# A change to a kernel

A Trainium2 kernel in raw Bass. Each change is traced through the code before it is run; then its result is given, and at the end why.

## The inputs

From the reference program:

~~~python
kernel_name = 'mk_decoder_preln_d2_seqx_r4_f83c89'
~~~

The reference program's inputs, by name, type and shape:

~~~text
x: float32 [16, 256, 256]
ctx_1024: float32 [16, 77, 256]
L0_attn_Wq_w: float32 [256, 256]
L0_attn_Wq_b: float32 [256]
L0_attn_Wk_w: float32 [256, 256]
L0_attn_Wk_b: float32 [256]
L0_attn_Wv_w: float32 [256, 256]
L0_attn_Wv_b: float32 [256]
L0_attn_convq_w: float32 [256, 256, 3]
L0_attn_convq_b: float32 [256]
L0_attn_convk_w: float32 [256, 256, 3]
L0_attn_convk_b: float32 [256]
L0_attn_qproj_w: float32 [256, 512]
L0_attn_qproj_b: float32 [256]
L0_attn_kproj_w: float32 [256, 512]
L0_attn_kproj_b: float32 [256]
L0_attn_tau1_w: float32 [512, 1, 3]
L0_attn_tau1_b: float32 [512]
L0_attn_tau2_w: float32 [16, 512, 1]
L0_attn_tau2_b: float32 [16]
L0_attn_del1_w: float32 [512, 1, 3]
L0_attn_del1_b: float32 [512]
L0_attn_del2_w: float32 [16, 512, 1]
L0_attn_del2_b: float32 [16]
L0_attn_out_w: float32 [256, 256]
L0_attn_out_b: float32 [256]
L0_xattn_Wq: float32 [256, 256]
L0_xattn_bq: float32 [256]
L0_xattn_Wk: float32 [256, 256]
L0_xattn_bk: float32 [256]
L0_xattn_Wv: float32 [256, 256]
L0_xattn_bv: float32 [256]
L0_xattn_Wp: float32 [256, 256]
L0_xattn_bp: float32 [256]
L0_ffn_W_router: float32 [8, 256]
L0_ffn_b_router: float32 [8]
L0_ffn_experts_inter: float32 [8, 256, 1024]
L0_ffn_experts_out: float32 [8, 1024, 256]
L1_attn_Wq: float32 [256, 256]
L1_attn_Wk: float32 [256, 256]
L1_attn_Wv: float32 [256, 256]
L1_attn_Wo: float32 [256, 256]
L1_xattn_w_cq: float32 [256]
L1_xattn_b_cq: float32 []
L1_xattn_w_c: float32 [256]
L1_xattn_b_c: float32 []
L1_xattn_w_q: float32 [256]
L1_xattn_b_q: float32 []
L1_xattn_W_l: float32 [256, 1024]
L1_xattn_b_l: float32 [256]
L1_ffn_gate_query: float32 [16, 256]
L1_ffn_log_temp: float32 []
L1_ffn_w1: float32 [16, 256, 1024]
L1_ffn_b1: float32 [16, 1024]
L1_ffn_w2: float32 [16, 1024, 256]
L1_ffn_b2: float32 [16, 256]
~~~

## The kernel

This version passes the check below. Parts that the changes do not touch are left out, as marked.

~~~python
from contextlib import ExitStack
import numpy as np
import concourse.bass as bass
from concourse import mybir
F32 = mybir.dt.float32
F16 = mybir.dt.float16
U32 = mybir.dt.uint32
ALU = mybir.AluOpType
ACT = mybir.ActivationFunctionType
AX = mybir.AxisListType
P = 128
B, S, D = 16, 256, 256
NT = S // P
TILES = B * NT
KT = D // P
H, DH = 16, 16
HP = H // 2
CTX = 77
TAPS = 3
# ... lines 20 to 62 left out
        self.before, self.now = before, now
        self.after = None if now is None else now + 1
    def count(self, each, done):
        return self.now * each if done == each else self.before * each + done
# ... lines 67 to 70 left out
def stagger(eng, twins, front, half):
# ... lines 72 to 75 left out
    first, second, last = (Turn(n, n + 1) for n in (0, 1, B // 2 - 1))
# ... lines 77 to 83 left out
def stagger_ahead(eng, twins, front, half):
    def both(this, after, w_before):
        half(twins[0], this, twins[1], this, w_before, after)
        if after:
            half(twins[1], this, twins[0], after, this, after)
    first, second, last = (Turn(n, n + 1) for n in (0, 1, B // 2 - 1))
    front(twins[0], first, second)
    both(first, second, None)
    with eng.Fori(1, B // 2 - 1) as i:
        this = Turn(i, eng.snap(i + 1))
# ... lines 94 to 99 stand in the diff
    for n, (a, b) in enumerate(((0, 0), (0, 1), (1, 0))):
        mm = pe.matmul(out, left[a], right[b], start=first and n == 0, stop=last and n == 2)
    return mm
def tiles(t, n=NT):
    return t.rearrange("p (n w) -> p n w", n=n)
def const_table():
# ... lines 106 to 119 left out
    half = DH // 2
# ... lines 121 to 127 left out
    c["count"] = np.tile(i, (P, 1))
# ... lines 129 to 132 left out
def columns(names_widths):
    at, out = 0, {}
# ... lines 135 to 143 left out
COL_AT, COL_COLS = columns([
# ... lines 145 to 153 left out
def attention_weights(nc, mem, dram):
    with ExitStack() as ctx:
# ... lines 156 to 160 left out
        banks = mem.banks
# ... lines 162 to 170 left out
        def part(fold, half, tap):
            return fold[:, (half * TAPS + tap) * D:(half * TAPS + tap + 1) * D]
        with nc.Block() as block:
            @block.scalar
            def _(act):
# ... lines 176 to 184 left out
                act.activation(mem.w_v[0][:, :], mem.w("a_v"), ACT.Copy).then_inc(sig["w_v_high"], 1)
            @block.sync
            def _(sp):
                sp.dma_start(raw[:, 0:WA_COLS // 2], dram["wa"][:, 0:WA_COLS // 2]).then_inc(sig["q_loaded"], 16)
                sp.dma_start(mem.consts[:, :], dram["consts"]).then_inc(sig["small_loaded"], 16)
                sp.dma_start(mem.cols[:, :], dram["cols"]).then_inc(sig["small_loaded"], 16)
# ... lines 191 to 197 left out
            def _(pe):
                n = 0
                for s, (side, fold, bias) in enumerate(sides):
                    pe.wait_ge(sig[side + "_loaded"], 16)
# ... lines 202 to 307 left out
STACK = 64
# ... lines 309 to 342 left out
        ins = dve.tensor_scalar(tiles(out)[:, t, :], mem.x[:, bass.ds(b * W2 + t * D, D)],
                                mem.mean[:, col], mem.rstd[:, col], ALU.subtract, ALU.mult)
    return ins
def transpose_entry(pe, mem, out, src):
    for h in range(KT):
        for t in range(NT):
            ins = pe.transpose(out[:, (h * NT + t) * P:(h * NT + t + 1) * P],
                               tiles(src)[:, t, h * P:(h + 1) * P], mem.const("ident"))
    return ins
# ... lines 352 to 364 left out
        ins = dve.bn_stats(mem.stats[:, bass.ds((b * NT + t) * 6, 6)], mem.x[:, bass.ds(b * W2 + t * D, D)])
    return ins
def transpose_stack(pe, mem, out, stack, t):
    v = stack[:, :].rearrange("p (t c s) -> p t c s", t=NT, s=2 * STACK)
    o = out.bitcast(F16)
    for c in range(HP):
        ins = pe.transpose(o[:, c * P:(c + 1) * P], v[:, t, c, :], mem.ident16[:, :])
    return ins
def first_attention(nc, mem):
    with ExitStack() as ctx:
        sig = Signals(nc, ctx)
        folds = [[t[:, :].rearrange("p (h k o) -> p h k o", h=KT, k=TAPS) for t in parts]
# ... lines 377 to 379 left out
        dwc, dwb = COL_AT["dw"][0], COL_AT["dw_b"][0]
        def heads(a):
            return a.rearrange("p (h d) -> p h d", d=DH)
        def fp16_bank(bank):
            return bank.bitcast(F16).rearrange("p (c t) -> p c t", c=HP)
        probs = [ctx.enter_context(nc.sbuf_tensor(f"a_probs{i}", [P, 4 * S], F32)) for i in range(4)]
# ... lines 386 to 388 left out
        twins = []
        for p in range(2):
            def sb(name, cols, dt=F32):
                return ctx.enter_context(nc.sbuf_tensor(f"a_{name}{p}", [P, cols], dt))
            u = Twin(sig, p)
# ... lines 394 to 399 stand in the diff
            u.qf, u.kf, u.qs = sb("qf", W2), sb("kf", W2), sb("qs", W2)
            u.on, u.on_t = u.kf, u.qs
            u.td = sb("td", NT * 2 * H)
            u.nm = sb("nm", NT * H)
            u.q_t, u.k_t = sb("q_t", HP * S, F16), sb("k_t", HP * S, F16)
            u.rec = sb("rec", NT * H)
# ... lines 406 to 409 left out
            u.qst, u.kst = (t[:, :].rearrange("p (a c) -> p a c", c=STACK) for t in (u.q_stack, u.k_stack))
            u.v_v = mem.v_aug[p][:, :].rearrange("p (t h c) -> p t h c", t=NT, c=32)
            u.qt_v, u.kt_v = (t[:, :].rearrange("p (c t) -> p c t", t=S) for t in (u.q_t, u.k_t))
            u.td_v = u.td[:, :].rearrange("p (t s h) -> p t s h", t=NT, s=2)
            u.o_t_v = tiles(o_t[:, :], 4)
# ... lines 415 to 429 stand in the diff
                    for t in range(NT):
                        for h in range(KT):
                            mm = split_product(pe, u.high[:, t * D:(t + 1) * D],
# ... lines 433 to 454 stand in the diff
                                           u.dw_v[:, s * 4 + c, :], start=True, stop=True,
                                           tile_position=(0, 32 * c), skip_group_check=True)
                    mm.then_inc(u["td_parts_made"], 1)
                def sum_tau_delta(u, i):
                    pe.wait_ge(u["td_parts_ready"], i.now)
                    for t in range(NT):
                        for s in range(2):
                            mm = pe.matmul(u.low[:, (t * 2 + s) * H:(t * 2 + s + 1) * H],
# ... lines 463 to 499 stand in the diff
                    if c == 1 and w:
# ... lines 501 to 519 stand in the diff
                        for r in range(4):
                            c, p = 2 * g + r // 2, r % 2
                            mm = pe.matmul(bk[32 * r:32 * r + 32, 0:S], u.v_v[:, kt, 4 * g + r, :],
                                           probs[c % 4][:, (p * NT + kt) * S:(p * NT + kt + 1) * S],
                                           start=kt == 0, stop=kt == NT - 1, tile_position=(0, 32 * r),
                                           skip_group_check=True)
                    mm.then_inc(u["weighed"], 1)
                def turn_weighed(u, i):
                    now = i.now
                    for g in range(4):
                        pe.wait_ge(u[f"o_t_ready{g}"], now)
                    for t in range(NT):
                        for g in range(4):
# ... lines 533 to 540 stand in the diff
                    for t in range(NT):
                        for h in range(KT):
                            mm = pe.matmul(u.high[:, t * D:(t + 1) * D], u.on_t_v[:, h, t * P:(t + 1) * P],
# ... lines 544 to 595 stand in the diff
                    act.wait_ge(u["conv_done"], i.now)
                    act.activation(u.dw[:, :], u.dw[:, :], ACT.Gelu).then_inc(u["gelu_ready"], 1)
                def copy_td_parts(u, i):
                    act.wait_ge(u["td_parts_made"], i.now)
                    act.activation(u.td_parts[:, :], u.low, ACT.Copy).then_inc(u["td_parts_ready"], 1)
                def exp_td(u, i):
                    act.wait_ge(u["td_logits"], i.now)
                    act.activation(u.td[:, :], u.td[:, :], ACT.Exp, scale=-1.0).then_inc(u["td_exp"], 1)
                def high_queries(u, i):
                    act.wait_ge(u["qs_ready"], i.now)
                    act.wait_ge(u["q_again_made1"], i.before)
# ... lines 607 to 630 stand in the diff
                def front(w, j, v):
                    pad_x(w, j)
                    pad_x(twins[1], j)
                    gelu(w, j)
# ... lines 635 to 664 stand in the diff
                    pool.wait_ge(u["k_ready"], i.now)
                    pool.wait_ge(u["k_t_made1"], i.before)
# ... lines 667 to 671 left out
                def convolve(u, i, part):
                    if part == 0:
                        pool.wait_ge(u["x_pad_ready"], i.now)
                        pool.wait_ge(u["td_parts_made"], i.before)
                        settle(pool, sig)
                    for c in (2 * part, 2 * part + 1):
                        for k, to in enumerate((u.dw_v[:, c, :], tiles(taps[0][:, :])[:, c % 2, :],
                                                tiles(taps[1][:, :])[:, c % 2, :])):
# ... lines 680 to 687 stand in the diff
                    order.wait()
                    out = u.dw[:, 2 * part * S:2 * (part + 1) * S]
                    order.step(pool.tensor_tensor(out, out, taps[0][:, :], ALU.add))
                    order.wait()
                    if part == 3:
                        pool.sem_inc(u["conv_done"], 1)
                def front(w, j, v):
# ... lines 695 to 700 left out
                def half(u, i, w, j, w_before, v):
# ... lines 702 to 709 left out
            def _(dve):
                order = Order(dve, sig["dve_step"])
                def low_x(u, i):
                    dve.wait_ge(u["x_high"], i.now)
                    dve.wait_ge(u["v_made"], i.before)
                    dve.tensor_tensor(u.x_parts[1][:, :, 1:S + 1], u.xp[:, :, 1:S + 1], u.x_parts[0][:, :, 1:S + 1],
                                      ALU.subtract).then_inc(u["x_parts_ready"], 1)
                def norm(u, i):
                    dve.wait_ge(u["td_made"], i.before)
                    normalize(dve, mem, i.before * 2 + u.p, u.xn[:, :]).then_inc(u["xn_ready"], 1)
                def take_v(u, i):
                    dve.wait_ge(u["v_made"], i.now)
                    dve.wait_ge(u["weighed"], i.count(4, 0))
                    for t in range(NT):
                        ins = dve.tensor_tensor(u.v_v[:, t, :, 0:DH], heads(u.high[:, t * D:(t + 1) * D]),
# ... lines 725 to 735 stand in the diff
                        ins = dve.tensor_tensor(tiles(u.td[:, :])[:, t, :], u.low[:, t * 2 * H:(t + 1) * 2 * H],
                                                mem.row("a_td"), ALU.add)
                    order.step(ins)
                    order.wait()
                    dve.tensor_scalar(u.td[:, :], u.td[:, :], -85.0, None, ALU.max).then_inc(u["td_logits"], 1)
                def scale_queries(u, i):
# ... lines 742 to 746 left out
                    dve.wait_ge(u["q_ready"], i.now)
# ... lines 748 to 753 left out
                def stack_keys(u, i):
                    dve.wait_ge(u["k_hi"], i.now)
                    dve.tensor_tensor(u.kst[:, :, DH:2 * DH], heads(u.kf[:, :]), u.kst[:, :, 0:DH], ALU.subtract)
                    deltas = u.td_v[:, :, 1, :]
                    kd = u.k_stack[:, :].rearrange("p (t h c) -> p t h c", t=NT, c=STACK)
                    order.step(dve.tensor_copy(kd[:, :, :, C_DELTA], deltas))
                    order.wait()
                    dve.tensor_tensor(kd[:, :, :, C_DELTA + 1], deltas, kd[:, :, :, C_DELTA],
                                      ALU.subtract).then_inc(u["k_stack_ready"], 1)
                def stack_queries(u, i):
                    dve.wait_ge(u["q_hi"], i.now)
# ... lines 765 to 784 stand in the diff
                                      ALU.subtract).then_inc(u["neg_max_ready"], 1)
                def copy_again(u, i):
                    dve.wait_ge(u["q_again_made1"], i.now)
                    dve.tensor_copy(u.qt_v[:, :, P:2 * P], fp16_bank(u.low)).then_inc(u["q_again_ready1"], 1)
# ... lines 789 to 794 stand in the diff
                def front(w, j, v):
                    norm(w, j)
                    norm(twins[1], j)
                    low_x(w, j)
                    low_x(twins[1], j)
                    take_qk(w, j)
                    take_v(w, j)
                    take_td(w, j)
# ... lines 803 to 842 stand in the diff
        r = rec[:, t * H:(t + 1) * H]
# ... lines 844 to 851 left out
        ins = dve.tensor_tensor(tiles(on[:, :])[:, t, :].rearrange("p (h d) -> p h d", d=DH), o[:, :, 0:DH],
                                r.unsqueeze(2).to_broadcast([P, H, DH]), ALU.mult)
    ins.then_inc(u["on_ready"], 1)
def cross_attention(nc, mem, dram):
    with ExitStack() as ctx:
# ... lines 857 to 861 left out
        twins = []
        for p in range(2):
            def sb(name, cols, dt=F32):
                return ctx.enter_context(nc.sbuf_tensor(f"b_{name}{p}", [P, cols], dt))
            u = Twin(sig, p)
            u.bank = mem.banks[4 * p:4 * p + 4]
            u.xn, u.q = sb("xn", W2), sb("q", W2)
# ... lines 869 to 876 left out
        with nc.Block() as block:
# ... lines 878 to 885 left out
            def _(pe):
# ... lines 887 to 895 left out
                def pair(i, now, last):
                    for u in twins:
                        pe.wait_ge(u["xn_ready"], now)
                        pe.wait_ge(u["o_t_ready"], i)
                        transpose_entry(pe, mem, u.bank[1], u.xn[:, :]).then_inc(u["xn_transposed"], 1)
# ... lines 901 to 908 left out
                    for u in twins:
                        pe.wait_ge(u["k_ready"], now)
                        pe.wait_ge(u["v_ready"], now)
# ... lines 912 to 915 left out
                    for u in twins:
                        pe.wait_ge(u["q_ready"], now)
                        transpose_entry(pe, mem, u.bank[0], u.q[:, :]).then_inc(u["q_transposed"], 1)
                    for u in twins:
                        pe.wait_ge(u["q_t_ready"], now)
# ... lines 921 to 925 left out
                        mm.then_inc(u["weighed"], 1)
# ... lines 927 to 941 left out
            def _(act):
                act.preload_act_table(ACT.Exp)
                def exp_keys(i):
                    for u in twins:
                        act.wait_ge(u["k_shifted"], value(act, i + 1))
                        act.activation(u.k[0:CTX, :], u.k[0:CTX, :], ACT.Exp).then_inc(u["k_exp"], 1)
                def pair(i, now, last):
                    for u in twins:
                        act.wait_ge(u["xn_transposed"], now)
                        act.activation(u.xn_t[:, :], u.bank[1], ACT.Copy).then_inc(u["xn_t_ready"], 1)
# ... lines 952 to 1057 left out
def router_logits(nc, mem, dram, logits):
    R = 4
    with ExitStack() as ctx:
        sig = Signals(nc, ctx)
        xn, xn_t = ([ctx.enter_context(nc.sbuf_tensor(f"c_{n}{p}", [P, W2], F32)) for p in range(R)]
                    for n in ("xn", "xn_t"))
        bank, w_r, xt_v = mem.banks, tiles(mem.w("router"), KT), [tiles(t[:, :], KT) for t in xn_t]
# ... lines 1065 to 1134 left out
        bank = mem.banks
# ... lines 1136 to 1140 left out
        count = mem.const("count")
# ... lines 1142 to 1233 left out
def expert_blocks(nc, mem, dram, token):
    CT, HALF, IT = CAP0 // P, CAP0 // 2, F0 // P
# ... lines 1236 to 1239 left out
        def sb(name, cols, dt=F32):
# ... lines 1241 to 1249 left out
        bank = mem.banks
# ... lines 1251 to 1403 left out
        def fp16_bank(bank):
            return bank.bitcast(F16).rearrange("p (c t) -> p c t", c=HP)
        prods = [ctx.enter_context(nc.sbuf_tensor(f"d_prods{i}", [P, 8 * P], F32)) for i in range(4)]
        twins = []
# ... lines 1408 to 1415 left out
            u.xn, u.xn_t = sb("xn", W2), sb("xn_t", KT * S)
# ... lines 1417 to 1425 left out
            u.rec, u.on, u.on_t = sb("rec", NT * H), sb("on", W2), sb("on_t", KT * S)
# ... lines 1427 to 1437 left out
                def turn_x(u, i):
                    pe.wait_ge(u["xn_ready"], i.now)
                    pe.wait_ge(u["on_t_copied"], i.before)
                    transpose_entry(pe, mem, u.low, u.xn[:, :]).then_inc(u["xn_transposed"], 1)
                def project_qk(u, i, t):
                    if t == 0:
                        pe.wait_ge(u["xn_t_ready"], i.now)
                        pe.wait_ge(u["on_ready"], i.before)
                    for h in range(KT):
                        mm = pe.matmul(u.ring_bank[t], u.xt_v[:, h, t * P:(t + 1) * P], w_qkv[:, h, 0:QK],
                                       start=h == 0, stop=h == KT - 1)
                    mm.then_inc(u[f"qk_made{t}"], 1)
# ... lines 1450 to 1467 left out
                def turn_stacks(u, i):
                    pe.wait_ge(u["q_stack_ready"], i.now)
                    transpose_stack(pe, mem, u.ring_bank[0], u.q_stack, 0).then_inc(u["q_t_made0"], 1)
                    transpose_stack(pe, mem, u.ring_bank[1], u.q_stack, 1).then_inc(u["q_t_made1"], 1)
                    pe.wait_ge(u["k_stack_ready"], i.now)
                    pe.wait_ge(u["kv_ready"], i.now)
                    transpose_stack(pe, mem, u.high, u.k_stack, 0).then_inc(u["k_t_made0"], 1)
                    pe.wait_ge(u["q1_ready"], i.now)
                    transpose_stack(pe, mem, u.low, u.k_stack, 1).then_inc(u["k_t_made1"], 1)
# ... lines 1477 to 1506 left out
                def turn_weighed(u, i):
                    pe.wait_ge(u["masked"], i.count(8, 8))
                    for t in range(NT):
                        pe.wait_ge(u[f"o_t_ready{t}"], i.now)
                        for g in range(4):
                            mm = pe.transpose(u.ring_bank[t][:, g * P:(g + 1) * P], u.o_t_v[:, t, g, :],
                                              mem.const("ident"))
                        mm.then_inc(u[f"o_made{t}"], 1)
                def turn_o(u, i):
                    pe.wait_ge(u["on_ready"], i.now)
                    transpose_entry(pe, mem, u.low, u.on[:, :]).then_inc(u["on_transposed"], 1)
                def output(u, i):
                    pe.wait_ge(u["on_t_copied"], i.now)
                    for t in range(NT):
                        for h in range(KT):
                            mm = pe.matmul(u.high[:, t * D:(t + 1) * D], u.ont_v[:, h, t * P:(t + 1) * P],
                                           w_o[:, h, :], start=h == 0, stop=h == KT - 1)
                    mm.then_inc(u["out_made"], 1)
# ... lines 1525 to 1581 left out
                def copy_queries(u, i):
                    for t in range(NT):
                        act.wait_ge(u[f"q_t_made{t}"], i.now)
                        act.activation(u.qt_v[:, :, t * P:(t + 1) * P], fp16_bank(u.ring_bank[t]), ACT.Copy
                                       ).then_inc(u[f"q_t_ready{t}"], 1)
# ... lines 1587 to 1590 left out
                def copy_o(u, i):
                    act.wait_ge(u["on_transposed"], i.now)
                    act.activation(u.on_t[:, :], u.low, ACT.Copy).then_inc(u["on_t_copied"], 1)
# ... lines 1594 to 1724 left out
                def copy_keys(u, i):
                    for t, bk in enumerate((u.high, u.low)):
                        dve.wait_ge(u[f"k_t_made{t}"], i.now)
                        dve.tensor_copy(u.kt_v[:, :, t * P:(t + 1) * P], fp16_bank(bk)).then_inc(u[f"k_t_ready{t}"], 1)
# ... lines 1729 to 1735 left out
                def update(u, i):
                    residual_add(dve, sig, mem, i.before * 2 + u.p, i.now, u["out_made"], u.high, None, order, None
                                 ).then_inc(u["x_updated"], 1)
# ... lines 1739 to 1785 left out
        twins = []
# ... lines 1787 to 1791 left out
            u.xn, u.xn_t, u.c_t, u.c_n = sb("xn", W2), sb("xn_t", KT * S), sb("c_t", KT * CTX), sb("c_n", D)
# ... lines 1793 to 1977 left out
GROUPS, EB = 2, B // 2
def sinkhorn_experts(nc, mem, dram, out):
    with ExitStack() as ctx:
        def sb(name, cols, dt=F32, c=ctx):
            return c.enter_context(nc.sbuf_tensor("f_" + name, [P, cols], dt))
        rows = sb("rows", E1 * EB, U32)
# ... lines 1984 to 1991 left out
def gate_logits(nc, mem, dram, out, logits):
    R = 4
    with ExitStack() as ctx:
        sig = Signals(nc, ctx)
        xn = [ctx.enter_context(nc.sbuf_tensor(f"f_xn{p}", [P, W2], F32)) for p in range(R)]
        xn_t = [ctx.enter_context(nc.sbuf_tensor(f"f_xn_t{p}", [P, KT * S], F32)) for p in range(R)]
        inv_temp = ctx.enter_context(nc.sbuf_tensor("f_inv_temp", [P, 1], F32))
        bank, w_g, xt_v = mem.banks, tiles(mem.w("gate"), KT), [tiles(t[:, :], KT) for t in xn_t]
# ... lines 2000 to 2149 left out
        def sb(name, cols, dt=F32):
# ... lines 2151 to 2153 left out
        bank = mem.banks
# ... lines 2155 to 2191 left out
def gated_experts(nc, mem, dram, out, rows, gates):
    IT, CT, HALF = F1 // P, EB, 512
    NH = 2 * IT
    TB = (0, 2, 1, 3)
    with ExitStack() as ctx:
        sig = Signals(nc, ctx)
        def sb(name, cols, dt=F32):
# ... lines 2199 to 2209 left out
        bank = mem.banks
# ... lines 2211 to 2213 left out
        with nc.Block() as block:
# ... lines 2215 to 2265 left out
            def _(act):
                act.preload_act_table(ACT.Gelu_apprx_tanh)
                def prepare(p, e):
# ... lines 2269 to 2276 left out
                    act.activation(w2[p][0][:, :], raw2[:, :], ACT.Copy).then_inc(sig["w2_hi"], 1)
# ... lines 2278 to 2293 left out
            def _(dve):
                def prepare(p, e):
                    for k, tb in enumerate(TB):
                        h, c = divmod(tb, 2)
                        at = slice(c * HALF, (c + 1) * HALF)
# ... lines 2299 to 2303 left out
                def low_w2(p, e, k, n):
                    if k == 0:
                        dve.wait_ge(sig["w2_hi"], e.now)
                    at = slice(k * IT * D // n, (k + 1) * IT * D // n)
# ... lines 2308 to 2310 left out
                def expert(p, e, more):
                    dve.wait_ge(sig["y_made"], e.count(CT, 0))
                    for n in range(NH):
                        it, c = divmod(n, 2)
                        at = slice(c * HALF, (c + 1) * HALF)
# ... lines 2316 to 2342 left out
            def _(pool):
                def gather(e, first=False):
# ... lines 2345 to 2349 left out
                    pool.tensor_copy(from_row[:, :], rows[:, bass.ds(e.before * EB, EB)]).then_inc(sig["from_ready"], 1)
# ... lines 2351 to 2356 left out
                def add(p, e):
# ... lines 2358 to 2361 left out
                    pool.tensor_copy(to_row[:, :], rows[:, bass.ds(e.before * EB, EB)]).then_inc(sig["to_ready"], 1)
# ... lines 2363 to 2376 left out
class Memory:
    def __init__(self, nc, ctx):
        def sb(name, cols, dt=F32):
            return ctx.enter_context(nc.sbuf_tensor(name, [P, cols], dt))
# ... lines 2381 to 2384 left out
        self.cols = sb("cols", COL_COLS)
        self.bias = sb("bias", BIAS_COLS)
# ... lines 2387 to 2395 stand in the diff
        self.fold_q, self.fold_k = ([sb(f"fold_{s}{part}", KT * TAPS * D, F16) for part in ("hi", "lo")] for s in "qk")
        self.w_v = [sb("w_v" + part, KT * D, F16) for part in ("hi", "lo")]
        self.x_parts = [[sb(f"x_{part}{p}", KT * (S + 2), F16) for part in ("hi", "lo")] for p in range(2)]
        self.bias_q, self.bias_k = sb("bias_q", W2), sb("bias_k", W2)
        self.x_pad = [sb(f"x_pad{p}", KT * (S + 2)) for p in range(2)]
    def stacks(self, nc, ctx):
        def sb(name, cols, dt=F32):
            return ctx.enter_context(nc.sbuf_tensor(name, [P, cols], dt))
        self.slot = [sb(f"slot{k}", TILES, U32) for k in range(2)]
        self.choice_weight = [sb(f"choice_weight{k}", TILES) for k in range(2)]
        self.q_stack = [sb(f"q_stack{p}", NT * H * STACK, F16) for p in range(2)]
        self.k_stack = [sb(f"k_stack{p}", NT * H * STACK, F16) for p in range(2)]
# ... lines 2408 to 2419 left out
        mem = Memory(nc, ctx)
# ... lines 2421 to 2450 left out
def lay_out(i):
# ... lines 2452 to 2473 left out
    rows = {
# ... lines 2475 to 2481 left out
    dwb = [i[f"L0_attn_{n}1_b"].reshape(KT, P, 2).transpose(1, 0, 2).reshape(P, -1) for n in ("tau", "del")]
    def col(v):
        return v.reshape(KT, P).T
    cols = {
        "dw": np.concatenate(dw, 1), "dw_b": np.concatenate(dwb, 1),
        "q_b": col(i["L0_attn_Wq_b"]), "k_b": col(i["L0_attn_Wk_b"]),
        "cq_b": col(i["L0_attn_convq_b"]), "ck_b": col(i["L0_attn_convk_b"]),
        "w_cq": col(i["L1_xattn_w_cq"]), "w_c": col(i["L1_xattn_w_c"]), "w_q": col(i["L1_xattn_w_q"])}
# ... lines 2490 to 2514 left out
~~~

## The check

Each version is built for the chip and then run in the instruction-level simulator with its race detector on. The run must end, and the outputs must be finite and agree with the reference within bounds. A version can fail by a data race, a semaphore race, a deadlock, NaN or inf, wrong values, a read of memory that it has not written, or a refusal by the build. The simulator fills memory that was never written with NaN and refuses most reads of bytes that still belong to an earlier tile.

## Change 1, to the kernel above

~~~diff
--- before.py
+++ after.py
@@ -94,6 +94,7 @@
         both(this, Turn(this.now, eng.snap(i + 2)), Turn(i - 1, i))
     both(last, None, Turn(last.before - 1, last.before))
     half(twins[1], last, None, None, last, None)
+    return last
 def value(eng, v):
     return v if isinstance(v, int) else eng.snap(v)
 def split_product(pe, out, left, right, first, last):
@@ -394,6 +395,7 @@
             u.low, u.high = mem.banks[2 * p:2 * p + 2]
             u.ring = mem.rings[p][:, :]
             u.ring_bank = [u.ring[:, i * 512:(i + 1) * 512] for i in range(2)]
+            u.rows_pair = [mem.lower[p][:, :], u.ring]
             u.q_stack, u.k_stack = mem.q_stack[p], mem.k_stack[p]
             u.xn = sb("xn", W2)
             u.dw = sb("dw", 2 * KT * 2 * S)
@@ -415,15 +417,18 @@
             u.on_t_v = tiles(u.on_t[:, :], KT)
             u.o_bank = [u.high, u.low]
             twins.append(u)
-        def scores_bank(u, c, p):
-            return twins[(u.p + c) % 2].ring_bank[p]
+        def scores_ring(u, c):
+            return twins[(u.p + c) % 2].ring
+        def other(u):
+            return twins[1 - u.p]
         with nc.Block() as block:
             @block.tensor
             def _(pe):
-                def turn_x(u, i):
+                def turn_x(u, i, before):
                     pe.wait_ge(u["xn_ready"], i.now)
-                    pe.wait_ge(u["k_t_ready"], i.before)
-                    transpose_entry(pe, mem, u.low, u.xn[:, :]).then_inc(u["xn_transposed"], 1)
+                    if before:
+                        pe.wait_ge(other(u)["o_t_ready3"], before.now)
+                    transpose_entry(pe, mem, other(u).low, u.xn[:, :]).then_inc(u["xn_transposed"], 1)
                 def project_v(u, i):
                     pe.wait_ge(u["x_parts_ready"], i.now)
                     pe.wait_ge(u["x_updated"], i.before)
@@ -433,22 +438,24 @@
                                                [x[:, h, 1 + t * P:1 + (t + 1) * P] for x in u.x_parts],
                                                [w[:, h, :] for w in w_v], h == 0, h == KT - 1)
                     mm.then_inc(u["v_made"], 1)
-                def project_qk(u, i, side, t, part):
-                    if side == 0 and t == 0 and part == 0:
+                def project_qk(u, i, n):
+                    side, t, part = n // 4, n // 2 % 2, n % 2
+                    if n == 0:
                         pe.wait_ge(u["x_parts_ready"], i.now)
                         pe.wait_ge(u["on_ready"], i.before)
                     bk = u.ring_bank[side]
-                    for n in range(3 * part, 3 * part + 3):
-                        k, h = divmod(n, KT)
+                    for m in range(3 * part, 3 * part + 3):
+                        k, h = divmod(m, KT)
                         mm = split_product(pe, bk[:, t * D:(t + 1) * D],
                                            [x[:, h, k + t * P:k + (t + 1) * P] for x in u.x_parts],
-                                           [f[:, h, k, :] for f in folds[side]], n == 0, n == TAPS * KT - 1)
+                                           [f[:, h, k, :] for f in folds[side]], m == 0, m == TAPS * KT - 1)
                     if t == NT - 1 and part == 1:
                         mm.then_inc(u[("q_made", "k_made")[side]], 1)
-                def tau_delta(u, i):
+                def tau_delta(u, i, x_turned):
                     pe.wait_ge(u["gelu_ready"], i.now)
-                    pe.wait_ge(u["x_pad_ready"], i.now)
                     pe.wait_ge(u["on_t_copied"], i.before)
+                    if x_turned:
+                        pe.wait_ge(other(u)["x_pad_ready"], x_turned.now)
                     for s in range(2):
                         for c in range(4):
                             mm = pe.matmul(u.low[32 * c:32 * c + 32, s * S:(s + 1) * S], w_td[:, s, c, :],
@@ -463,37 +470,39 @@
                                            u.td_parts[:, s * S + t * P:s * S + (t + 1) * P], mem.const("quarters"),
                                            start=True, stop=True)
                     mm.then_inc(u["td_made"], 1)
-                def turn_stacks(u, i):
-                    now = i.now
-                    pe.wait_ge(u["v_ready"], now)
-                    pe.wait_ge(u["q_stack_ready"], now)
+                def turn_queries(u, i):
+                    pe.wait_ge(u["v_ready"], i.now)
+                    pe.wait_ge(u["q_stack_ready"], i.now)
                     transpose_stack(pe, mem, u.high, u.q_stack, 0).then_inc(u["q_t_made0"], 1)
-                    transpose_stack(pe, mem, u.ring_bank[0], u.q_stack, 1).then_inc(u["q_t_made1"], 1)
-                    pe.wait_ge(u["k_stack_ready"], now)
-                    transpose_stack(pe, mem, u.ring_bank[1], u.k_stack, 0).then_inc(u["k_t_made0"], 1)
+                    pe.wait_ge(u["td_logits"], i.now)
+                    transpose_stack(pe, mem, u.low, u.q_stack, 1).then_inc(u["q_t_made1"], 1)
+                def turn_keys(u, i):
+                    pe.wait_ge(u["k_stack_ready"], i.now)
+                    pe.wait_ge(u["q_t_ready0"], i.now)
+                    transpose_stack(pe, mem, u.high, u.k_stack, 0).then_inc(u["k_t_made0"], 1)
+                    pe.wait_ge(u["q_t_ready1"], i.now)
                     transpose_stack(pe, mem, u.low, u.k_stack, 1).then_inc(u["k_t_made1"], 1)
-                def rows(u, i, s):
+                def rows(u, i, s, before):
                     t, cp = divmod(s, 4)
                     if s == 0:
-                        pe.wait_ge(u["k_t_ready"], i.now)
-                        pe.wait_ge(u["q_t_ready0"], i.now)
-                        pe.wait_ge(u["q_t_ready1"], i.now)
-                    for p in range(2):
-                        if s:
-                            pe.wait_ge(u["max_taken"], i.count(16, 2 * s - 1 + p))
-                        part = slice(STACK * p, STACK * (p + 1))
-                        for c2 in range(2):
-                            mm = pe.matmul(u.ring_bank[p][:, c2 * S:(c2 + 1) * S],
+                        pe.wait_ge(u["k_t_ready0"], i.now)
+                        pe.wait_ge(u["k_t_ready1"], i.now)
+                    elif s == 1 and before:
+                        pe.wait_ge(other(u)["exp_done"], before.count(8, 8))
+                    elif s >= 2:
+                        pe.wait_ge(u["max_taken"], i.count(8, s - 1))
+                    for c2 in range(2):
+                        for p in range(2):
+                            part = slice(STACK * p, STACK * (p + 1))
+                            mm = pe.matmul(u.rows_pair[s % 2][:, (2 * p + c2) * S:(2 * p + c2 + 1) * S],
                                            u.qt_v[part, 2 * cp + c2, t * P:(t + 1) * P],
                                            u.kt_v[part, 2 * cp + c2, :], start=True, stop=True)
-                        mm.then_inc(u["rows_made"], 1)
-                def turn_again(u, i, v):
+                    mm.then_inc(u["rows_made"], 1)
+                def turn_again(u, i):
                     pe.wait_ge(u["neg_max_ready"], i.now)
-                    if v:
-                        pe.wait_ge(u["x_pad_ready"], v.now)
                     transpose_stack(pe, mem, u.high, u.q_stack, 0).then_inc(u["q_again_made0"], 1)
                     transpose_stack(pe, mem, u.low, u.q_stack, 1).then_inc(u["q_again_made1"], 1)
-                def columns_of_scores(u, i, w, j, c):
+                def columns_of_scores(u, i, w, j, w_before, c):
                     if c == 0:
                         pe.wait_ge(u["q_again_ready0"], i.now)
                         pe.wait_ge(u["q_again_ready1"], i.now)
@@ -501,19 +510,19 @@
                         pe.wait_ge(w["q_ready"], j.now)
                         pe.wait_ge(w["k_ready"], j.now)
                     elif c == 1:
-                        pe.wait_ge(twins[1 - u.p]["on_ready"], i.now)
-                    for p in range(2):
-                        if c >= 2:
-                            pe.wait_ge(u["exp_done"], i.count(16, 2 * c - 3 + p))
-                        part = slice(STACK * p, STACK * (p + 1))
-                        for kt in range(NT):
-                            mm = pe.matmul(scores_bank(u, c, p)[:, kt * S:(kt + 1) * S],
+                        pe.wait_ge(other(u)["on_ready"], w_before.now)
+                    if c >= 2:
+                        pe.wait_ge(u["exp_done"], i.count(8, c - 1))
+                    for kt in range(NT):
+                        for p in range(2):
+                            part = slice(STACK * p, STACK * (p + 1))
+                            mm = pe.matmul(scores_ring(u, c)[:, (p * NT + kt) * S:(p * NT + kt + 1) * S],
                                            u.kt_v[part, c, kt * P:(kt + 1) * P], u.qt_v[part, c, :],
                                            start=True, stop=True)
-                        mm.then_inc(u["cols_made"], 1)
+                    mm.then_inc(u["cols_made"], 1)
                 def weigh(u, i, g):
                     bk = u.o_bank[g % 2]
-                    pe.wait_ge(u["exp_done"], i.count(16, 4 * g + 4))
+                    pe.wait_ge(u["exp_done"], i.count(8, 2 * g + 2))
                     if g >= 2:
                         pe.wait_ge(u[f"o_t_ready{g - 2}"], i.now)
                     for kt in range(NT):
@@ -533,8 +542,10 @@
                             mm = pe.transpose(u.ring_bank[t][:, g * P:(g + 1) * P], u.o_t_v[:, g, t * P:(t + 1) * P],
                                               mem.const("ident"))
                         mm.then_inc(u[f"o_made{t}"], 1)
-                def turn_o(u, i):
+                def turn_o(u, i, x_turned):
                     pe.wait_ge(u["on_ready"], i.now)
+                    if x_turned:
+                        pe.wait_ge(other(u)["x_pad_ready"], x_turned.now)
                     transpose_entry(pe, mem, u.low, u.on[:, :]).then_inc(u["on_transposed"], 1)
                 def output(u, i):
                     pe.wait_ge(u["on_t_copied"], i.now)
@@ -544,52 +555,71 @@
                                            w_o[:, h, :], start=h == 0, stop=h == KT - 1)
                     mm.then_inc(u["out_made"], 1)
                 def front(w, j, v):
-                    turn_x(w, j)
-                    turn_x(twins[1], j)
-                    for side in range(2):
-                        for t in range(NT):
-                            for part in range(2):
-                                project_qk(w, j, side, t, part)
+                    turn_x(w, j, None)
+                    turn_x(twins[1], j, None)
+                    for n in range(8):
+                        project_qk(w, j, n)
                     project_v(w, j)
-                    tau_delta(w, j)
+                    tau_delta(w, j, j)
                     sum_tau_delta(w, j)
-                    turn_stacks(w, j)
+                    turn_queries(w, j)
+                    turn_keys(w, j)
                 def half(u, i, w, j, w_before, v):
-                    rows(u, i, 0)
+                    rows(u, i, 0, w_before)
                     if v:
-                        turn_x(u, v)
-                    for s in range(1, 8):
-                        if w:
-                            n = s - 1
-                            project_qk(w, j, n // 4, n // 2 % 2, n % 2)
-                        rows(u, i, s)
-                    if w:
-                        project_qk(w, j, 1, 1, 1)
-                    turn_again(u, i, v)
-                    if w:
-                        tau_delta(w, j)
+                        turn_x(u, v, w_before)
+                    rows(u, i, 1, w_before)
+                    if w_before:
+                        turn_weighed(other(u), w_before)
+                    rows(u, i, 2, w_before)
+                    if w_before:
+                        turn_o(other(u), w_before, v)
+                    if w:
+                        project_qk(w, j, 0)
+                    rows(u, i, 3, w_before)
+                    if w:
+                        project_qk(w, j, 1)
+                    if w_before:
+                        output(other(u), w_before)
+                    rows(u, i, 4, w_before)
+                    if w:
+                        project_qk(w, j, 2)
+                        project_qk(w, j, 3)
+                    rows(u, i, 5, w_before)
+                    if w:
+                        project_qk(w, j, 4)
+                        tau_delta(w, j, v)
+                    rows(u, i, 6, w_before)
+                    if w:
+                        project_qk(w, j, 5)
+                    rows(u, i, 7, w_before)
+                    if w:
+                        sum_tau_delta(w, j)
+                        project_qk(w, j, 6)
+                        project_qk(w, j, 7)
+                    turn_again(u, i)
                     for c in range(HP):
-                        columns_of_scores(u, i, w, j, c)
+                        columns_of_scores(u, i, w, j, w_before, c)
                         if w and c == 1:
-                            sum_tau_delta(w, j)
-                        if w and c == 2:
                             project_v(w, j)
                         if c >= 3 and c % 2:
                             weigh(u, i, c // 2 - 1)
+                        if w and c == 5:
+                            turn_queries(w, j)
+                    if w:
+                        turn_keys(w, j)
                     weigh(u, i, 3)
-                    turn_weighed(u, i)
-                    if w:
-                        turn_stacks(w, j)
-                    turn_o(u, i)
-                    output(u, i)
-                stagger_ahead(pe, twins, front, half)
+                last = stagger_ahead(pe, twins, front, half)
+                turn_weighed(twins[1], last)
+                turn_o(twins[1], last, None)
+                output(twins[1], last)
             @block.scalar
             def _(act):
                 def pad_x(u, i):
                     act.wait_ge(u["xn_transposed"], i.now)
                     act.wait_ge(u["v_made"], i.before)
                     act.wait_ge(u["conv_done"], i.before)
-                    act.activation(u.xp[:, :, 1:S + 1], tiles(u.low, KT), ACT.Copy).then_inc(u["x_pad_ready"], 1)
+                    act.activation(u.xp[:, :, 1:S + 1], tiles(other(u).low, KT), ACT.Copy).then_inc(u["x_pad_ready"], 1)
                     act.wait_ge(u["x_pad_ready"], i.now)
                     act.activation(u.x_parts[0][:, :, 1:S + 1], u.xp[:, :, 1:S + 1], ACT.Copy).then_inc(u["x_high"], 1)
                 def gelu(u, i):
@@ -607,24 +637,19 @@
                     act.activation(u.qst[:, :, 0:2 * DH].rearrange("p a (r d) -> p a r d", r=2),
                                    heads(u.qs[:, :]).unsqueeze(2).to_broadcast([P, NT * H, 2, DH]), ACT.Copy
                                    ).then_inc(u["q_hi"], 1)
-                def copy_queries(u, i):
-                    for t, bk in enumerate((u.high, u.ring_bank[0])):
-                        act.wait_ge(u[f"q_t_made{t}"], i.now)
-                        act.activation(u.qt_v[:, :, t * P:(t + 1) * P], fp16_bank(bk), ACT.Copy
-                                       ).then_inc(u[f"q_t_ready{t}"], 1)
+                def copy_turned_keys(u, i):
+                    act.wait_ge(u["k_t_made1"], i.now)
+                    act.activation(u.kt_v[:, :, P:2 * P], fp16_bank(u.low), ACT.Copy).then_inc(u["k_t_ready1"], 1)
                 def copy_again(u, i):
                     act.wait_ge(u["q_again_made0"], i.now)
                     act.activation(u.qt_v[:, :, 0:P], fp16_bank(u.high), ACT.Copy).then_inc(u["q_again_ready0"], 1)
                 def exponentials(u, i, c):
-                    other = i.before if u.p == 0 else i.now
-                    for p in range(2):
-                        act.wait_ge(u["cols_made"], i.count(16, 2 * c + p + 1))
-                        if c >= 4:
-                            act.wait_ge(u["weighed"], i.count(4, c // 2 - 1))
-                        else:
-                            act.wait_ge(twins[1 - u.p]["weighed"], other * 4)
-                        act.activation(probs[c % 4][:, p * 512:(p + 1) * 512], scores_bank(u, c, p), ACT.Exp
-                                       ).then_inc(u["exp_done"], 1)
+                    act.wait_ge(u["cols_made"], i.count(8, c + 1))
+                    if c >= 4:
+                        act.wait_ge(u["weighed"], i.count(4, c // 2 - 1))
+                    else:
+                        act.wait_ge(other(u)["weighed"], (i.before if u.p == 0 else i.now) * 4)
+                    act.activation(probs[c % 4][:, :], scores_ring(u, c), ACT.Exp).then_inc(u["exp_done"], 1)
                 def copy_o(u, i):
                     act.wait_ge(u["on_transposed"], i.now)
                     act.activation(u.on_t[:, :], u.low, ACT.Copy).then_inc(u["on_t_copied"], 1)
@@ -635,30 +660,28 @@
                     copy_td_parts(w, j)
                     exp_td(w, j)
                     high_queries(w, j)
-                    copy_queries(w, j)
+                    copy_turned_keys(w, j)
                 def half(u, i, w, j, w_before, v):
                     if v:
                         pad_x(u, v)
                     if w:
                         gelu(w, j)
+                    if w_before:
+                        copy_o(other(u), w_before)
+                    if w:
+                        copy_td_parts(w, j)
+                        exp_td(w, j)
                     copy_again(u, i)
-                    if w:
-                        copy_td_parts(w, j)
-                    exponentials(u, i, 0)
-                    exponentials(u, i, 1)
-                    if w:
-                        exp_td(w, j)
-                    exponentials(u, i, 2)
-                    exponentials(u, i, 3)
-                    exponentials(u, i, 4)
+                    for c in range(4):
+                        exponentials(u, i, c)
                     if w:
                         high_queries(w, j)
-                    for c in range(5, HP):
+                    for c in range(4, HP):
                         exponentials(u, i, c)
                     if w:
-                        copy_queries(w, j)
-                    copy_o(u, i)
-                stagger_ahead(act, twins, front, half)
+                        copy_turned_keys(w, j)
+                last = stagger_ahead(act, twins, front, half)
+                copy_o(twins[1], last)
             @block.gpsimd
             def _(pool):
                 def high_keys(u, i):
@@ -680,8 +703,7 @@
                             w = dwc + TAPS * c + k
                             ins = pool.tensor_scalar(
                                 to, u.xp[:, (c // 2) % 2, k:k + S], mem.cols[:, w:w + 1],
-                                mem.cols[:, dwb + c:dwb + c + 1] if k == 0 else None, ALU.mult,
-                                *([ALU.add] if k == 0 else []))
+                                mem.cols[:, dwb + c:dwb + c + 1] if k == 0 else 0.0, ALU.mult, ALU.add)
                     order.step(ins)
                     order.wait()
                     order.step(pool.tensor_tensor(taps[0][:, :], taps[0][:, :], taps[1][:, :], ALU.add))
@@ -725,11 +747,11 @@
                                                 heads(mem.row("a_v")), ALU.add)
                     ins.then_inc(u["v_ready"], 1)
                 def take_qk(u, i):
+                    dve.wait_ge(u["q_made"], i.now)
+                    dve.wait_ge(u["on_transposed"], i.before)
+                    dve.tensor_tensor(u.qf[:, :], u.ring_bank[0], mem.bias_q[:, :], ALU.add).then_inc(u["q_ready"], 1)
                     dve.wait_ge(u["k_made"], i.now)
-                    dve.wait_ge(u["on_transposed"], i.before)
                     dve.tensor_tensor(u.kf[:, :], u.ring_bank[1], mem.bias_k[:, :], ALU.add).then_inc(u["k_ready"], 1)
-                    dve.wait_ge(u["q_made"], i.now)
-                    dve.tensor_tensor(u.qf[:, :], u.ring_bank[0], mem.bias_q[:, :], ALU.add).then_inc(u["q_ready"], 1)
                 def take_td(u, i):
                     dve.wait_ge(u["td_made"], i.now)
                     for t in range(NT):
@@ -765,20 +787,22 @@
                     dve.memset(u.qst[:, :, C_MAX:C_MAX + 2], 0.0)
                     dve.tensor_tensor(u.qst[:, :, 2 * DH:3 * DH], heads(u.qs[:, :]), u.qst[:, :, 0:DH],
                                       ALU.subtract).then_inc(u["q_stack_ready"], 1)
+                def copy_queries(u, i):
+                    for t, bk in enumerate((u.high, u.low)):
+                        dve.wait_ge(u[f"q_t_made{t}"], i.now)
+                        dve.tensor_copy(u.qt_v[:, :, t * P:(t + 1) * P], fp16_bank(bk)).then_inc(u[f"q_t_ready{t}"], 1)
                 def copy_keys(u, i):
-                    for t, bk in enumerate((u.ring_bank[1], u.low)):
-                        dve.wait_ge(u[f"k_t_made{t}"], i.now)
-                        ins = dve.tensor_copy(u.kt_v[:, :, t * P:(t + 1) * P], fp16_bank(bk))
-                    ins.then_inc(u["k_t_ready"], 1)
+                    dve.wait_ge(u["k_t_made0"], i.now)
+                    dve.tensor_copy(u.kt_v[:, :, 0:P], fp16_bank(u.high)).then_inc(u["k_t_ready0"], 1)
                 def maximum(u, i, s):
                     t, cp = divmod(s, 4)
-                    for p in range(2):
-                        dve.wait_ge(u["rows_made"], i.count(16, 2 * s + p + 1))
-                        at = t * H + 4 * cp + p
-                        dve.tensor_reduce(u.nm[:, at:at + 3:2], tiles(u.ring_bank[p]), AX.X, ALU.max, negate=True
-                                          ).then_inc(u["max_taken"], 1)
+                    dve.wait_ge(u["rows_made"], i.count(8, s + 1))
+                    at = t * H + 4 * cp
+                    dve.tensor_reduce(u.nm[:, at:at + 4].rearrange("q (c p) -> q p c", p=2),
+                                      u.rows_pair[s % 2].rearrange("q (p c k) -> q p c k", p=2, c=2), AX.X, ALU.max,
+                                      negate=True).then_inc(u["max_taken"], 1)
                 def stack_maxima(u, i):
-                    dve.wait_ge(u["max_taken"], i.count(16, 16))
+                    dve.wait_ge(u["max_taken"], i.count(8, 8))
                     order.step(dve.tensor_copy(u.qst[:, :, C_MAX], u.nm[:, :]))
                     order.wait()
                     dve.tensor_tensor(u.qst[:, :, C_MAX + 1], u.nm[:, :], u.qst[:, :, C_MAX],
@@ -789,6 +813,8 @@
                 def take_weighed(u, i, g):
                     dve.wait_ge(u["weighed"], i.count(4, g + 1))
                     dve.tensor_copy(u.o_t_v[:, g, :], u.o_bank[g % 2][:, 0:S]).then_inc(u[f"o_t_ready{g}"], 1)
+                def divide(u, i):
+                    divide_by_sums(dve, u, i.now, order, u.ring_bank, u.rec, u.on)
                 def update(u, i):
                     residual_add(dve, sig, mem, i.before * 2 + u.p, i.now, u["out_made"], u.high,
                                  mem.row("a_out"), order, tmp[:, :]).then_inc(u["x_updated"], 1)
@@ -803,40 +829,49 @@
                     scale_queries(w, j)
                     stack_keys(w, j)
                     stack_queries(w, j)
+                    copy_queries(w, j)
                     copy_keys(w, j)
                     order.restart()
                 def half(u, i, w, j, w_before, v):
                     if v:
                         norm(u, v)
-                    for s in range(8):
-                        maximum(u, i, s)
+                    maximum(u, i, 0)
+                    maximum(u, i, 1)
+                    if w_before:
+                        divide(other(u), w_before)
+                    maximum(u, i, 2)
+                    maximum(u, i, 3)
+                    if v:
+                        low_x(u, v)
+                    maximum(u, i, 4)
+                    if w_before:
+                        update(other(u), w_before)
+                    maximum(u, i, 5)
+                    maximum(u, i, 6)
+                    maximum(u, i, 7)
+                    if w:
+                        take_td(w, j)
                     stack_maxima(u, i)
                     copy_again(u, i)
                     if w:
                         take_qk(w, j)
-                    if w_before:
-                        update(twins[1 - u.p], w_before)
-                    if w:
-                        take_td(w, j)
                         scale_queries(w, j)
                         take_v(w, j)
+                        stack_keys(w, j)
                     take_weighed(u, i, 0)
                     if w:
-                        stack_keys(w, j)
                         stack_queries(w, j)
-                    if v:
-                        low_x(u, v)
                     take_weighed(u, i, 1)
+                    if w:
+                        copy_queries(w, j)
                     take_weighed(u, i, 2)
+                    if w:
+                        copy_keys(w, j)
                     take_weighed(u, i, 3)
-                    dve.wait_ge(u["q_stack_ready"], i.now)
-                    divide_by_sums(dve, u, i.now, order, u.ring_bank, u.rec, u.on)
-                    if w:
-                        copy_keys(w, j)
-                    else:
-                        update(u, i)
                     order.restart()
-                stagger_ahead(dve, twins, front, half)
+                last = stagger_ahead(dve, twins, front, half)
+                divide(twins[1], last)
+                update(twins[1], last)
 def divide_by_sums(dve, u, now, order, o_bank, rec, on, floor=None):
     for t in range(NT):
         o = o_bank[t].rearrange("p (h c) -> p h c", c=32)
@@ -2387,9 +2422,9 @@
         self.wb = sb("wb", WB_COLS)
         self.ident16 = sb("ident16", P, F16)
         self.sig = Signals(nc, ctx)
-        lower = [ctx.enter_context(nc.psum_tensor(f"bank{i}", [P, 512], F32)) for i in range(4)]
+        self.lower = [ctx.enter_context(nc.psum_tensor(f"bank{i}", [P, 1024], F32)) for i in range(2)]
         self.rings = [ctx.enter_context(nc.psum_tensor(f"ring{i}", [P, 1024], F32)) for i in range(2)]
-        self.banks = [t[:, :] for t in lower] + [r[:, i * 512:(i + 1) * 512] for r in self.rings for i in range(2)]
+        self.banks = [r[:, i * 512:(i + 1) * 512] for r in self.lower + self.rings for i in range(2)]
     def attention(self, nc, ctx):
         def sb(name, cols, dt=F32):
             return ctx.enter_context(nc.sbuf_tensor(name, [P, cols], dt))
~~~

### Trace

1. Hunks in order.
- `stagger_ahead` returns `last`.
- `u.rows_pair` pairs `mem.lower[p]` (low plus high) with `u.ring`; `scores_ring` and `other` are new.
- PE: `turn_x` targets `other(u).low`; `project_qk` takes n = 0..7; `tau_delta` and `turn_o` take `x_turned`; `turn_stacks` splits; `rows`, `columns_of_scores` and `weigh` count by 8.
- PE `half` moves the previous twin's `turn_weighed`, `turn_o` and `output` into the next half, with a tail after the loop.
- ACT: `pad_x` reads `other(u).low`; `copy_turned_keys`; one 1024-wide Exp per c; `copy_o` moves.
- Pool: `tensor_scalar` gets 0.0 and add.
- DVE: `take_qk` is swapped; `copy_queries`, `copy_keys`, `maximum`, `divide` and the order in `half` change.
- PSUM: four 512 tensors become two of 1024.

2. PSUM size and views. Two lower tensors of 1024 fp32 take 4 banks and the rings take 4, so 8 of 8. `banks[2p:2p+2]` are the two halves of `lower[p]`, so `rows_pair[0]` is exactly low plus high. Bitcasting a half-slice was already done on `ring_bank[0]` in the printed old code, so that form builds.

3. Does any matmul cross a bank or collide by row tile? In `rows`, offset (2p+c2)*256 gives p=0 columns 0..511 and p=1 columns 512..1023. The two row tiles (partitions 0:64 and 64:128) therefore always write different banks. Columns use (p*2+kt)*256, with the same split. The Trainium skill's TensorE page states that matmuls start and end in program order, so the increment on the last one covers all four.

4. `maximum` reads [q, p, c, k] over two banks and writes `nm[at:at+4]` viewed as (c p) -> p c. The head is 4cp + 2*c2 + p, which is the old `at + p` stepping by 2. Values agree. One VectorE read may span banks, per the advanced-details page.

5. `rows` counts. s=0 writes u.low/u.high and waits `k_t_ready0` and `k_t_ready1`, the two copies out of those banks. s=2 waits max_taken 1, s=3 waits 2, s=7 waits 6: each is the maximum two trips back on the same pair. s=1 writes u.ring, last read by the other twin's c=7, since (1-p+7)%2 = p; it waits `exp_done` at `before.count(8, 8)`. On the first half `before` is None, but `k_t_ready0` follows `k_stack_ready`, `k_hi` and `k_ready`, so the ring's projections were read already.

6. Crossed x transposes, traced with t0 and t1. Front: t0's x goes to t1.low and t1's x to t0.low. `tau_delta(w, j, j)` on t0 waits t1's x_pad_ready 1 before overwriting t0.low. First half: `turn_x(t0, second, None)` overwrites t1.low with no bank wait of its own. Can ACT still be reading it? `xn_ready` 2 comes after `norm` waits td_made 1, which follows gelu, conv_done and t0's x_pad_ready 1. Closed by `dve.wait_ge(u["td_made"], i.before)`.

7. Middle trip, u = t0, w = t1. `turn_x(t0, v, w_before)` waits t1's `o_t_ready3`, the copy of weigh 3 out of t1.low. `turn_o(t1)` then waits t0's x_pad_ready at v, and `tau_delta(t1, j, v)` waits both `on_t_copied` and that x_pad_ready. Then `sum_tau_delta` waits `td_parts_ready`, `turn_queries` waits `td_logits`, and `turn_keys` waits `q_t_ready1`. Each use of low has its reader closed.

8. High of w: `output` follows `turn_weighed`, which waits all four o_t_ready. `project_v` waits `x_updated` at j.before, `turn_queries` waits `v_ready`, and `turn_keys` waits `q_t_ready0`. Ring of w: `turn_weighed` follows o_t_ready3, hence exp 8; `project_qk` n=0 waits `on_ready` from `divide`; c=1 waits q_ready and k_ready, or `on_ready` of `w_before` in the last half where w is None.

9. Shared SBUF. `o_t` belongs to both twins, and its transposes now happen in the other twin's half. Could `take_weighed(u, 0)` overwrite it early? It waits `weighed`, raised by PE after `turn_weighed(other)` in PE order. `probs`: c<4 waits the other twin's 4 weighs; c=4 waits 1 and c=6 waits 2, matching c%4 reuse.

10. Aliases on = kf, on_t = qs. `divide` writes kf after `stack_keys`; the removed `q_stack_ready` wait on DVE is implied by PE's wait in `turn_queries`, ahead of the weighing whose result it consumes. The waits inside `divide_by_sums` are not shown. `take_qk` waits `on_transposed` before both writes. `scale_queries` writes qs after `output` read it: `update` passes `out_made` to `residual_add` earlier on DVE.

11. Deadlock, one half. DVE: norm, max 0, max 1, divide, max 2, max 3, low_x, max 4, update, max 5..7, take_td. PE: rows 0, turn_x, rows 1, turn_weighed, rows 2, turn_o, qk0, rows 3, qk1, output, rows 4 and on. divide needs turn_weighed, after rows 1; rows 2 needs max 0 only. update needs output, which needs `copy_o`, behind pad_x and gelu on ACT. take_td needs the PE sum after rows 7, and rows 7 needs max 6. No cycle.

12. Second part. project_v follows c=1, which needs take_qk, placed before take_v. high_queries on ACT follows exp 3; stack_queries needs it and take_weighed 0. turn_queries after weigh 1 needs only these. copy_queries follows take_weighed 1; turn_keys follows weigh 2; weigh 3 needs o_t_ready1 and exp 7, which needs weighed 2. It runs through.

13. Pool: does `k_ready` now depend on `conv_done`? Yes, since PE's qk 7 follows the sum, which follows gelu(w, j). That would lock only if Pool put high_keys(w, j) ahead of convolve(w, j). Pool's `half` body is left out; ACT already padded both twins in `front`, and padding (u, v) in each half points to the convolution running one half ahead. The added `0.0, ALU.mult, ALU.add` keeps the value.

14. Ends. `last` is Turn(7, 8). Half t1 drains t0 with `w_before = last`, and the tail drains t1 on PE, ACT and DVE alike. No `order.restart()` follows the tail; the `Order` body is not shown, and nothing in this block uses it afterwards.

15. Other WARs. x_parts are rewritten after `v_made`, behind all eight qk pieces. q_t is overwritten by `copy_again` only after `neg_max_ready`. In `project_qk` each accumulation ends before the next start in that bank, and the interleaved rows write the other twin's banks.

16. Weighing. No fault is found. The riskiest access is x of one twin in the other's low bank, closed by `pe.wait_ge(other(u)["o_t_ready3"], before.now)` and by the x_pad_ready waits in `turn_o` and `tau_delta`. The remaining doubt is the unseen Pool order, as a possible hang. The forecast is a pass.

Verdict before the run: it passes the check (chance of passing: 84 in 100).

### Result

The version passed the check.

## Why change 1 passed

A near version deadlocked:

~~~text
DeadlockException: Deadlock detected!
simulate(): machine quiescent with 32 timeline(s) still parked — deadlock:
  core 0 I-2287: parked on SemWait { wait: SyncWait { sync_type: semaphore, id: 105, ant_name: Some("xn_transposed_0_21"), wait_mode: sem_ge_imm, wait_value: Some(2), wait_reg: None }, receive_overhead_ns: 4 }
  core 0 I-2676: parked on SemWait { wait: SyncWait { sync_type: semaphore, id: 141, ant_name: Some("x_pad_ready_0_56"), wait_mode: sem_ge_imm, wait_value: Some(2), wait_reg: None }, receive_overhead_ns: 8 }
[cut]
~~~

From that version to this one:

~~~diff
--- before.py
+++ after.py
@@ -425,7 +425,8 @@
             @block.tensor
             def _(pe):
-                def turn_x(u, i):
+                def turn_x(u, i, before):
                     pe.wait_ge(u["xn_ready"], i.now)
-                    pe.wait_ge(other(u)["o_t_ready3"], i.before)
+                    if before:
+                        pe.wait_ge(other(u)["o_t_ready3"], before.now)
                     transpose_entry(pe, mem, other(u).low, u.xn[:, :]).then_inc(u["xn_transposed"], 1)
                 def project_v(u, i):
@@ -555,6 +556,6 @@
                     mm.then_inc(u["out_made"], 1)
                 def front(w, j, v):
-                    turn_x(w, j)
-                    turn_x(twins[1], j)
+                    turn_x(w, j, None)
+                    turn_x(twins[1], j, None)
                     for n in range(8):
                         project_qk(w, j, n)
@@ -567,5 +568,5 @@
                     rows(u, i, 0, w_before)
                     if v:
-                        turn_x(u, v)
+                        turn_x(u, v, w_before)
                     rows(u, i, 1, w_before)
                     if w_before:
~~~

The riskiest place was `turn_x`, which writes one twin's x into the other twin's low bank and must wait until that bank's last weighing has been copied. The wait needs the turn that has already been weighed.

In `half(twins[0], this, twins[1], this, w_before, after)`, twin 1 has finished only `w_before.now`, which equals `this.before`. The near version waited for `v.before`, which equals `this.now`. In the first half, `v` is `Turn(1, 2)`, so PE waits for twin 1's `o_t_ready3` to reach 1. That needs `weigh`, which PE issues only in the next half.

The message fits: `xn_transposed_0_21` is awaited at 2 (`pad_x` on ACT), and `x_pad_ready_0_56` at 2 (likely Pool's `convolve`). PE's own wait is not among the printed lines, so that link is likely. In twin 1's halves both expressions give `this.now`.

The passing line is `pe.wait_ge(other(u)["o_t_ready3"], before.now)` under `if before:`. Without it in the first half, `norm`'s wait on `td_made` keeps the write behind twin 0's earlier read. The deciding rule comes from the code: an in-order queue must not wait on work it issues later.

On a chip. No chip run of this version is shown, and a pass in the simulator leaves that open.

The trace in hindsight. The forecast was right. Steps 6 and 7 decided it: they find the low-bank hazard and its waits, but step 7 never compares `w_before.now` with `v.before`, and step 11 says "No cycle" without testing `turn_x`'s wait, the one that deadlocked the near version.

Step 11, "rows 7 needs max 6", is false: s=7 waits for count 6, met by `maximum` 0 to 5, so max 5 suffices. Step 12, "needs only these", is false: `turn_queries` also waits `td_logits`, raised earlier by `take_td`. Neither changes the verdict.

Step 13 guessed Pool's left-out order; step 10 left `divide_by_sums` waits unseen; step 14 left `Order` unseen. The pass settles these doubts for the simulator.

To carry over. When a software-pipelined kernel lends one twin's PSUM bank to the other, check each cross-twin wait's value against the turn that twin has already issued on the same queue, in the first half and in both halves of a middle trip.
